# Two routed expert layers around masked attention, with residual additions

A Trainium2 kernel in Tile, and a series of changes to it. Each change is traced through the code, then its result is given.

The kernel normalises 4096 rows, sends each to its two best of eight experts, adds the results back, runs attention over 16 batches, and repeats the expert layer. Each expert layer is cut into three parts: `scatter` places normalised rows in a DRAM scratch `part.x` in tiles of 128 rows per expert, `experts` loads them in groups of `JG`, multiplies them and stores `part.y`, and `combine` gathers and adds the rows to `xs`. Generators interleave this work: `experts_of` runs one part's tiles beside the transfers of another and starts the following part before it returns, and `steps` runs attention by batch and head pair with step tables. The streams of PE, Pool, DVE and Activation keep the order of the code under `tc.manual_schedule`, and tracked accesses to tiles supply the waits. Tile slots come from pools with a fixed `bufs` per tag, and PSUM pools are opened and closed around each phase.

## The inputs

The reference program's inputs, by name, type and shape:

~~~text
L0_attn_x: float32 [16, 256, 128]
L0_attn_WQ: float32 [128, 128]
L0_attn_WK: float32 [128, 128]
L0_attn_WV: float32 [128, 128]
L0_attn_WO: float32 [128, 128]
L0_ffn_gate_w: float32 [8, 128]
L0_ffn_w1: float32 [8, 256, 128]
L0_ffn_w2: float32 [8, 128, 256]
L0_ffn_w3: float32 [8, 256, 128]
~~~

## The kernel

This version passes the check below. Parts that the changes do not touch are left out, as marked.

~~~python
import itertools
from contextlib import ExitStack
from types import SimpleNamespace
import concourse.bass as bass
import concourse.tile as tile
from concourse import mybir
from concourse.bass import ts
from concourse.masks import make_identity
from concourse._compat import with_exitstack
FP = mybir.dt.float32
BF = mybir.dt.bfloat16
I32 = mybir.dt.int32
AF = mybir.ActivationFunctionType
ALU = mybir.AluOpType
AX = mybir.AxisListType
PSUM = bass.MemoryType.PSUM
P = 128
NB, SEQ, D = 16, 256, 128
NH, DK = 16, 8
NE, NHID = 8, 256
NHC = NHID // P
NG = NH // 4
SET = (0, 0, 0, 1)
FROM = ((0,) * 4, (DK,) * 4, (2 * DK,) * 4, (0, 0, DK, DK))
TOP = (24, 25, 26, 27)
BLK = 512
NBLK = NB * SEQ // BLK
TPB = BLK // P
NT = NB * SEQ // P
EPS = 1e-5
HT = NT // 2
JG = 3
NJG = 13
class InTurn:
    def __init__(self, *pools):
        self.pools = itertools.cycle(pools)
    def tile(self, *args, **kwargs):
        return next(self.pools).tile(*args, **kwargs)
class Part:
    def __init__(self, first, blocks, scratch):
        self.first, self.blocks = first, blocks
        self.ht = blocks * TPB
        self.nj = 2 * self.ht + NE - 1
        self.ng = -(-self.nj // JG)
        self.x, self.y = scratch
MASKED = -1e30
@with_exitstack
def macaron_kernel(
    ctx: ExitStack,
    tc: tile.TileContext,
    x: bass.AP,
    wq: bass.AP,
    wk: bass.AP,
    wv: bass.AP,
    wo: bass.AP,
    gate_w: bass.AP,
    w1: bass.AP,
    w3: bass.AP,
    w2: bass.AP,
    out: bass.AP,
):
    nc = tc.nc
    const = ctx.enter_context(tc.tile_pool(name="const", bufs=1))
    xpool = ctx.enter_context(tc.tile_pool(name="xpool", bufs=1))
    tpool = ctx.enter_context(tc.tile_pool(name="tpool", bufs=2))
    work = ctx.enter_context(tc.tile_pool(name="work", bufs=2))
    small = ctx.enter_context(tc.tile_pool(name="small", bufs=6))
    beginning = ExitStack()
    beginning.enter_context(
        tc.manual_schedule(
            engines={
                mybir.EngineType.PE,
                mybir.EngineType.Pool,
                mybir.EngineType.DVE,
                mybir.EngineType.Activation,
            }
        )
    )
    xs = []
    for t in range(NBLK):
        xs.append(xpool.tile([P, TPB, D], FP, tag=f"x{t}", name=f"x{t}"))
    def load_x(*blocks):
        for t in blocks:
            nc.sync.dma_start(
                out=xs[t], in_=x[ts(t, BLK), :].rearrange("(c p) d -> p c d", p=P)
            )
    def scratch(name, blocks):
        rows = Part(0, blocks, (None, None)).nj * P
        return tuple(tc.dram_tile([rows, D], FP, name=f"{name}_{s}") for s in "xy")
    places = [scratch(f"rows{i}", n) for i, n in enumerate((1, 3, 4))]
    ZW = 16
    zeros = const.tile([P, ZW * D], FP)
    nc.vector.memset(zeros, 0.0)
    def clear(i, queue=nc.sync):
        rows = places[i][0].rearrange("(p c) d -> p (c d)", p=P)
        n = rows.shape[1]
        for at in range(0, n, ZW * D):
            w = min(ZW * D, n - at)
            queue.dma_start(out=rows[:, at : at + w], in_=zeros[:, 0:w])
    gw_sb = const.tile([D, NE], FP)
    nc.scalar.dma_start(out=gw_sb, in_=gate_w)
# ... lines 102 to 104 left out
    w13_sb = const.tile([D, NE, 2, NHID], FP)
    w2_sb = const.tile([P, NHC, NE, D], FP)
    w13_f = w13_sb.rearrange("d e w h -> d (e w h)")
    w2_f = w2_sb.rearrange("p c e d -> p (c e d)")
    for n, w in enumerate((w1, w3)):
        nc.sync.dma_start(out=w13_sb[:, :, n, :], in_=w.rearrange("d (e h) -> d e h", h=NHID))
    nc.sync.dma_start(out=w2_sb, in_=w2)
    clear(1)
    load_x(4, 5, 6, 7)
    wq_in = const.tile([D, NG, 4, 32], FP)
    wk_in = const.tile([D, NG, 4, 32], FP)
    wv_sb = const.tile([D, D], FP)
    wo_sb = const.tile([D, D], FP)
    nc.sync.dma_start(out=wq_in.rearrange("d g i c -> d (g i c)"), in_=wq)
    nc.sync.dma_start(out=wk_in.rearrange("d g i c -> d (g i c)"), in_=wk)
    nc.sync.dma_start(out=wv_sb, in_=wv)
    nc.sync.dma_start(out=wo_sb, in_=wo)
    ident = const.tile([P, P], FP)
    make_identity(nc, ident)
    neg_half = const.tile([P, TPB], FP)
    nc.gpsimd.memset(neg_half, -0.5)
    rank = const.tile([P, HT, NE], FP)
    for e in range(NE):
        nc.gpsimd.memset(rank[:, :, e], float(NE - e))
    ones_b = const.tile([P, P], BF)
    nc.vector.memset(ones_b, 1.0)
    before_f = const.tile([P, P], FP)
# ... lines 132 to 141 left out
    before_b = const.tile([P, P], BF)
    nc.vector.tensor_scalar(before_b, before_f, -1.0, None, ALU.add)
    zero8 = const.tile([P, NE], FP)
    nc.vector.memset(zero8, 0.0)
    goes_on = {}
    for blocks in (1, 3, 4):
        n = blocks * TPB
        go = const.tile([P, NE, n], FP, tag=f"goes_on{n}", name=f"goes_on{n}")
# ... lines 150 to 152 left out
    jgrid_i = const.tile([1, NJG * 4, NE], I32)
# ... lines 154 to 156 left out
    jgrid = const.tile([1, NJG * 4, NE], FP)
    nc.vector.tensor_copy(jgrid, jgrid_i)
    logits = const.tile([P, NT, NE], FP)
    placed, mpads, tops, vaugs = [], [], [], []
    def cleared(shape, tag):
        t = const.tile(shape, FP, tag=tag, name=tag)
        names = " ".join("abcd"[: len(shape) - 1])
        nc.scalar.copy(t.rearrange(f"p {names} -> p ({names})"), zeros[:, 0:1024])
        return t
    def value_columns(i):
        vaugs.append(cleared([P, 2, NH, 32], f"vaug{i}"))
    def value_ones(i):
        va = vaugs[i]
        va6 = va.rearrange("p k (j m i) c -> p (k j) m i c", j=2, m=2)
        for m in range(2):
            nc.gpsimd.memset(va6[:, :, m, :, 16 * m + DK], 1.0)
    for i in range(2):
        mpads.append(cleared([P, 2, NG, 4, 32], f"mpad{i}")[:, :, 0 : NG // 2])
        tops.append(const.tile([P, NG, 4, 3], FP, tag=f"top{i}", name=f"top{i}"))
    for i in range(2):
        value_columns(i)
    def moments(t):
        return finished(moments_in_steps(t))
    def finished(steps):
        while True:
            try:
                next(steps)
            except StopIteration as e:
                return e.value
    def moments_in_steps(t):
        xt = xs[t]
        st = small.tile([P, TPB, 6], FP, tag="bnst", name="st")
        mv = small.tile([P, TPB, 2], FP, tag="bnmv", name="mv")
# ... lines 190 to 194 left out
        ve = small.tile([P, TPB], FP, tag="ve", name="ve")
        nc.vector.tensor_scalar(ve, mv[:, :, 1], EPS, None, ALU.add)
        rstd = small.tile([P, TPB], FP, tag="rstd", name="rstd")
        nc.gpsimd.tensor_tensor(rstd, ve, neg_half, ALU.pow)
        return mv, rstd
    def normed_in_steps(t, mv, rstd):
        less = small.tile([P, TPB], FP, tag="less", name="less")
        nc.vector.scalar_tensor_tensor(less, mv[:, :, 0], -1.0, rstd, ALU.mult, ALU.mult)
        yield
        xn = xpool.tile([P, TPB, D], FP, tag=f"xn{t}", name=f"xn{t}")
        for c in range(TPB):
            if c == TPB // 2:
                yield
            nc.scalar.activation(
                xn[:, c, :],
                xs[t][:, c, :],
                AF.Identity,
                scale=rstd[:, c : c + 1],
                bias=less[:, c : c + 1],
            )
        return xn
    def normed_by_scalar(t, mv, rstd, shared=False):
        less = small.tile([P, TPB], FP, tag="less", name="less")
        nc.vector.scalar_tensor_tensor(less, mv[:, :, 0], -1.0, rstd, ALU.mult, ALU.mult)
        xn = xpool.tile([P, TPB, D], FP, tag=f"xn{t}", name=f"xn{t}")
        for c in range(TPB):
            if shared and c >= TPB // 2:
                nc.vector.tensor_scalar(
                    xn[:, c, :],
# ... lines 224 to 226 left out
                    ALU.subtract,
                    ALU.mult,
                )
                continue
# ... lines 231 to 238 left out
    def norm_in_steps(t):
        mv, rstd = yield from moments_in_steps(t)
        yield
        return (yield from normed_in_steps(t, mv, rstd))
    def transposed(t, xn, ps, cuts=1):
        pt = ps.tile([P, BLK], FP, tag="misc", name="pt")
        for c in range(TPB):
            nc.tensor.transpose(pt[:, ts(c, P)], xn[:, c, :], ident)
        xnT = tpool.tile([D, BLK], FP, tag=f"xnT{t % 2}", name=f"xnT{t}")
        for h in range(cuts):
            w = BLK // cuts
            nc.scalar.copy(xnT[:, ts(h, w)], pt[:, ts(h, w)])
        return xnT
    untaken = {}
    def gate_logits(t, xnT, ps, late=False):
        pl = ps.tile([P, TPB, NE], FP, tag="misc", name="pl")
        for c in range(TPB):
            nc.tensor.matmul(
                out=pl[:, c, :], lhsT=xnT[:, ts(c, P)], rhs=gw_sb, start=True, stop=True
            )
        untaken[t] = pl
        if not late:
            take_logits(t)
    def take_logits(t):
        nc.vector.tensor_copy(logits[:, ts(t, TPB), :], untaken.pop(t))
    def route(part, ps):
        return finished(route_in_steps(part, ps))
    def route_in_steps(part, ps, fine=False, placed_at=None):
# ... lines 267 to 269 left out
        def new(name, shape=full, dt=FP, bufs=2):
            if ht in shape:
                at = shape.index(ht)
                big = work.tile(
                    shape[:at] + [HT] + shape[at + 1 :], dt, tag=f"g_{name}", name=name, bufs=bufs
                )
                return big[tuple([slice(None)] * at + [slice(0, ht)])]
            return work.tile(shape, dt, tag=f"g_{name}", name=name, bufs=bufs)
        def over(v):
            return v.unsqueeze(2).to_broadcast(full)
        def first_max(v, n):
            m = new(f"m{n}", [P, ht])
            nc.vector.tensor_reduce(m, v, AX.X, ALU.max)
            r = new(f"r{n}")
            nc.vector.tensor_tensor(r, v, over(m), ALU.is_equal)
            if fine:
                yield
            nc.vector.tensor_tensor(r, r, rank[:, 0:ht, :], ALU.mult)
            rm = new(f"rm{n}", [P, ht])
            nc.vector.tensor_reduce(rm, r, AX.X, ALU.max)
            hot = new(f"hot{n}")
            nc.vector.tensor_tensor(hot, r, over(rm), ALU.is_equal)
            return m, hot
        m1, hot1 = yield from first_max(lg, 1)
        yield
        rest = new("rest")
        nc.vector.scalar_tensor_tensor(rest, hot1, -3.0e38, lg, ALU.mult, ALU.add)
        m2, hot2 = yield from first_max(rest, 2)
        yield
        bf = work.tile([P, NE * HT], BF, tag="g_both", name="both")[:, 0 : NE * ht]
        both = bf.rearrange("p (e t) -> p t e", e=NE)
        nc.vector.tensor_tensor(both, hot1, hot2, ALU.add)
        d = new("d", [P, ht])
        nc.vector.tensor_tensor(d, m2, m1, ALU.subtract)
        yield
        pp = (ps or pools["side"]).tile([P, 2, NE * ht], FP, tag="misc", name="pc")
        for n, w in enumerate((ones_b, before_b)):
            nc.tensor.matmul(out=pp[:, n, :], lhsT=w, rhs=bf, start=True, stop=True)
        sums = work.tile([P, NE * HT], FP, tag="g_sums", name="sums")[:, 0 : NE * ht]
        nc.vector.tensor_tensor_scan(sums, goes_on[ht], pp[:, 0, :], 0.0, ALU.mult, ALU.add)
        ahead = work.tile([P, NE * HT], FP, tag="g_ahead", name="ahead")[:, 0 : NE * ht]
        nc.vector.tensor_tensor(ahead, sums, pp[:, 1, :], ALU.add)
        yield
        count = sums[:, ht - 1 :: ht]
        ci = new("ci", [P, NE], I32)
        nc.vector.tensor_scalar(ci, count, float(P - 1), None, ALU.add)
        nc.vector.tensor_scalar(ci, ci, 7, None, ALU.arith_shift_right)
        nt = new("nt", [P, NE])
        nc.vector.tensor_copy(nt, ci)
        upto = new("upto", [P, NE])
        nc.vector.tensor_tensor_scan(upto, nt, zero8, 0.0, ALU.add, ALU.add)
        base = new("base", [P, NE])
        nc.vector.tensor_tensor(base, upto, nt, ALU.subtract)
        yield
        ex = new("ex", [P, ht])
        nc.scalar.activation(ex, d, AF.Exp)
        row = new("row")
        nc.vector.scalar_tensor_tensor(
            row,
            base.unsqueeze(1).to_broadcast(full),
            float(P),
            ahead.rearrange("p (e t) -> p t e", e=NE),
            ALU.mult,
            ALU.add,
        )
        rows = new("rows", [P, 2, ht])
        pick = new("pick")
        for n, hot in enumerate((hot1, hot2)):
            if fine and n:
                yield
            nc.vector.tensor_tensor(pick, hot, row, ALU.mult)
            nc.vector.tensor_reduce(rows[:, n, :], pick, AX.X, ALU.add)
        rowi = new("rowi", [P, 2, ht], I32, bufs=3)
        nc.vector.tensor_copy(rowi, rows)
        if placed_at is not None:
            placed_at(rowi)
        yield
        grid = [1, part.ng * 4, NE]
        past = work.tile([1, NJG * 4, NE], FP, tag="g_past", name="past")[:, 0 : part.ng * 4, :]
        nc.vector.tensor_tensor(
            past,
            jgrid[:, 0 : part.ng * 4, :],
            upto[0:1, :].unsqueeze(1).to_broadcast(grid),
            ALU.is_ge,
        )
        if fine:
            yield
        ej = work.tile([1, NJG * 4], FP, tag="g_ej", name="ej")[:, 0 : part.ng * 4]
        nc.vector.tensor_reduce(ej, past, AX.X, ALU.add)
        eji = work.tile([1, NJG * 4], I32, tag="g_eji", name="eji", bufs=3)
        nc.vector.tensor_scalar(eji[:, 0 : part.ng * 4], ej, float(NE - 1), None, ALU.min)
        den = new("den", [P, ht])
        nc.vector.tensor_scalar(den, ex, 2.0, 2.0, ALU.mult, ALU.add)
        c = new("c", [P, 2, ht], bufs=3)
        nc.vector.reciprocal(c[:, 0, :], den)
        nc.vector.tensor_tensor(c[:, 1, :], ex, c[:, 0, :], ALU.mult)
        return rowi, eji, c
    def scatter(part, xns, rowi):
        key = f"scatter{groups[0]}"
        groups[0] += 1
        for t in range(part.ht):
            for n in range(2):
                i = nc.gpsimd.indirect_dma_start(
                    out=part.x,
                    out_offset=bass.IndirectOffsetOnAxis(ap=rowi[:, n, t : t + 1], axis=0),
                    in_=xns[part.first + t // TPB][:, t % TPB, :],
                    in_offset=None,
# ... lines 377 to 380 left out
    def apart(i, key):
        tc.declare_no_dep(i.ins, group=key, reason="rows of their own")
        tc.add_to_no_dep_group(key, i.ins)
    def experts(part, eji):
        loaded, xTs, gs, es, ws = {}, {}, {}, {}, {}
        ys = {}
        def tiles(g):
            return min(JG, part.nj - g * JG)
        def load(g):
            xg = work.tile([P, JG, D], FP, tag="xg", name="xg", bufs=3)
            n = tiles(g)
            nc.sync.dma_start(
                out=xg[:, 0:n, :],
                in_=part.x[g * JG * P : (g * JG + n) * P, :].rearrange("(c p) d -> p c d", p=P),
            )
            loaded[g] = xg
        def turn(g):
# ... lines 398 to 404 left out
            px = made.banks.x.tile([P, JG, P], FP, tag="x", name="px")
# ... lines 406 to 408 left out
            xT = work.tile([D, JG, P], FP, tag="xgT", name="xgT", bufs=2)
            nc.scalar.copy(xT[:, 0 : tiles(g), :], px[:, 0 : tiles(g), :])
            xTs[g] = xT
        def weigh(j):
            g, c = divmod(j, JG)
            wt = work.tile([D, 2 * NHC, P], FP, tag="wt", name="wt", bufs=3)
            nc.vector.tensor_copy(
                wt.rearrange("d k h -> d (k h)"),
                w13_f[:, bass.ds(es[g][c] * (2 * NHID), 2 * NHID)],
            )
            ws[j] = wt
        def hidden(j):
            g, c = divmod(j, JG)
            ph = made.banks.h.tile([P, 2, NHC, P], FP, tag="h", name="ph")
# ... lines 423 to 431 left out
            gt = work.tile([P, NHC, P], FP, tag="gt", name="gt", bufs=4)
# ... lines 433 to 437 left out
            return ph
        def gated(j, ph):
            gt = gs[j]
            if made.by_tanh:
                nc.vector.scalar_tensor_tensor(gt, gt, 1.0, ph[:, 0], ALU.add, ALU.mult)
                nc.vector.scalar_tensor_tensor(gt, gt, 0.5, ph[:, 1], ALU.mult, ALU.mult)
            else:
                nc.vector.tensor_tensor(gt, gt, ph[:, 1], ALU.mult)
        def project(j):
            g, c = divmod(j, JG)
            if c == 0:
                ys[g] = made.banks.y.tile([P, JG, D], FP, tag="y", name="py")
            gt = gs.pop(j)
            for hc in range(NHC):
                nc.tensor.matmul(
                    out=ys[g][:, c, :],
                    lhsT=gt[:, hc, :],
                    rhs=w2_f[:, bass.ds(es[g][c] * D + hc * (NE * D), D)],
                    start=(hc == 0),
                    stop=(hc == NHC - 1),
                )
            if c == tiles(g) - 1:
                n = c + 1
                yg = work.tile([P, JG, D], FP, tag="yg", name="yg", bufs=3)
                nc.scalar.copy(yg[:, 0:n, :], ys.pop(g)[:, 0:n, :])
                nc.scalar.dma_start(
                    out=part.y[g * JG * P : (g * JG + n) * P, :].rearrange(
                        "(c p) d -> p c d", p=P
                    ),
                    in_=yg[:, 0:n, :],
                )
        def fetch():
            load(0)
            load(1)
        def begin(banks):
            made.banks = banks
            turn(0)
            weigh(0)
            weigh(1)
            made.begun = True
        def run():
            for j in range(part.nj + 2):
                made.at = j
                ph = hidden(j) if j < part.nj else None
                if j < part.nj and j % JG == 0:
                    g = j // JG
                    if g + 2 < part.ng:
                        load(g + 2)
                    if g + 1 < part.ng:
                        turn(g + 1)
                if j + 2 < part.nj:
                    weigh(j + 2)
                if ph is not None:
                    gated(j, ph)
                if 0 <= j - 2:
                    project(j - 2)
                yield
        made = SimpleNamespace(part=part, fetch=fetch, begin=begin, tiles=run(), begun=False, by_tanh=False)
        return made
    def combine(part, rowi, c, after_block):
        late = []
        def add():
            t, n, yt = late.pop(0)
            b, k = divmod(t, TPB)
            xt = xs[part.first + b]
            nc.vector.scalar_tensor_tensor(
                xt[:, k, :], yt, c[:, n, t : t + 1], xt[:, k, :], ALU.mult, ALU.add
            )
            if k == TPB - 1 and n == 1:
                after_block(part.first + b)
        for t in range(part.ht):
            for n in range(2):
                yt = work.tile([P, D], FP, tag="yt", name="yt", bufs=8)
                nc.gpsimd.indirect_dma_start(
                    out=yt,
                    out_offset=None,
                    in_=part.y,
                    in_offset=bass.IndirectOffsetOnAxis(ap=rowi[:, n, t : t + 1], axis=0),
                )
                late.append((t, n, yt))
                if len(late) > 4:
                    add()
                yield
        while late:
            add()
    tick = const.tile([P, 1], FP)
    def every_other(transfers):
        for _ in transfers:
            yield
            yield
    def psum(stack, name, bufs, side=None):
        return stack.enter_context(tc.tile_pool(name=name, bufs=bufs, space=PSUM, side=side))
    def expert_banks(stack, one, hidden, side=None):
        return SimpleNamespace(
            x=psum(stack, "ps_x", one, side),
            h=psum(stack, "ps_h", hidden, side),
            y=psum(stack, "ps_y", one, side),
        )
    def manual():
        return tc.manual_schedule(
            engines={
                mybir.EngineType.PE,
                mybir.EngineType.Pool,
                mybir.EngineType.DVE,
                mybir.EngineType.Activation,
            }
        )
# ... lines 545 to 555 left out
    ):
        following = None
        def transfer():
            nc.gpsimd.memset(tick, 0.0)
            return next(beside, done)
        done = object()
        with opened or ExitStack() as stack:
            one = 1 if side[1] else 2
            if opened is None:
                banks = expert_banks(stack, one, 3 if side[1] else 4)
            else:
                banks = work.banks
                more = psum(stack, "ps_h2", 2)
                banks.h = InTurn(banks.h, more)
            if side[0]:
                pools["first"], pools["banks"] = psum(stack, "ps_f", 1), side[0]
            if side[1]:
                pools["side"] = psum(stack, "ps_m", side[1])
            stack.enter_context(manual())
            if not work.begun:
                work.fetch()
                work.begin(banks)
            work.banks = banks
            for _ in work.tiles:
                j = work.at
                for _ in range(pulls(j)):
                    next(aside, None)
                for _ in range(rate(j) if j >= 2 else 0):
                    transfer()
                if j == work.part.nj:
                    for _ in aside:
                        pass
                    while ahead and transfer() is not done:
                        pass
                    if then is not None:
                        following = then()
                        following.fetch()
                        following.begin(banks)
            while transfer() is not done:
                pass
        return following
    def attention(after):
        NP = NH // 2
        normed, ahead, xns, routes = {}, {}, {}, []
        qps, kps, qms = {}, {}, {}
        moves = []
        routing = [False]
        def ready(t):
            ahead[t] = yield from norm_in_steps(t)
            yield
        def project(b):
            if b % 2 == 0:
                normed[b // 2] = transposed(b // 2, ahead[b // 2], pools["side"])
                yield
            xT = normed[b // 2][:, ts(b % 2, SEQ)]
            qp = qps[b] = work.tile([P, NG, SEQ], FP, tag="qp", name="qp", bufs=3)
            kp = kps[b] = work.tile([P, 2, SEQ], FP, tag="kp", name="kp", bufs=3)
            def columns(i, pp):
                nc.tensor.matmul(out=pp, lhsT=placed[i], rhs=xT, start=True, stop=True)
            def both():
                pp = pools["side"].tile([P, SEQ], FP, tag="misc", name="ppb")
                columns(2, pp)
                nc.scalar.activation(qp[:, NG - 1, :], pp, AF.Copy, scale=q_own[:, NG - 1 : NG])
                for to, of in ((0, P // 2), (P // 2, 0)):
                    to, of = slice(to, to + P // 2), slice(of, of + P // 2)
                    nc.scalar.activation(
                        kp[to, 1, :], pp[of, :], AF.Identity, bias=k_bias[to, 1:2]
                    )
            pp = pools["side"].tile([P, SEQ], FP, tag="misc", name="ppq")
            columns(0, pp)
            for j in range(NG - 1):
                nc.scalar.activation(qp[:, j, :], pp, AF.Copy, scale=q_own[:, j : j + 1])
            yield
            pp = pools["side"].tile([P, SEQ], FP, tag="misc", name="ppk")
            columns(1, pp)
            nc.scalar.activation(kp[:, 0, :], pp, AF.Identity, bias=k_bias[:, 0:1])
            yield
            both()
            yield
            va = vaugs[b % 3]
            pv = pools["side"].tile([P, 2, D], FP, tag="misc", name="pv")
            for kt in range(2):
                nc.tensor.matmul(
                    out=pv[:, kt, :], lhsT=xT[:, ts(kt, P)], rhs=wv_sb, start=True, stop=True
                )
            va6 = va.rearrange("p k (j m i) c -> p (k j) m i c", j=2, m=2)
            pv6 = pv.rearrange("p k (j m i c) -> p (k j) m i c", j=2, m=2, i=4)
            for m in range(2):
                nc.scalar.copy(va6[:, :, m, :, 16 * m : 16 * m + DK], pv6[:, :, m, :, :])
            yield
# ... lines 646 to 686 left out
        def weights(s):
            pT = work.tile([P, 2, 384], FP, tag="pT", name="pT", bufs=5)
# ... lines 689 to 700 left out
        def scores(b, p):
            s2 = pools["second"].tile([P, 2, 512], FP, tag="w", name="sw") if b >= 0 else None
            s1 = None
            if b + 1 < NB:
                s1 = [pools["first"].tile([P, 512], FP, tag="m", name="sm", bufs=pools["banks"]) for _ in range(2)]
            one = first_scores(b + 1, p ^ 1, s1) if s1 is not None else iter(())
            two = second_scores(b, p, s2) if s2 is not None else iter(())
            for _ in range(2):
                next(one, None)
                next(two, None)
            if s1 is not None:
                maxima(b + 1, p ^ 1, s1)
            return weights(s2) if s2 is not None else None
        def gather_tops(b, jj):
            m, top = mpads[b % 2], tops[b % 2]
            def cols(q):
                return m[:, q, jj, :, TOP[2 * jj] : TOP[2 * jj] + 2].rearrange("p i j -> p j i")
            g = slice(2 * jj, 2 * jj + 2)
            nc.vector.tensor_tensor(cols(1), top[:, g, :, 0], top[:, g, :, 1], ALU.max)
            nc.vector.tensor_copy(cols(0), top[:, g, :, 2])
        def fold(b, jj):
            m = mpads[b % 2]
            if jj == 0:
                qms[b] = work.tile([P, NG, SEQ], FP, tag="qm", name="qm")
            pm = pools["side"].tile([P, SEQ], FP, tag="misc", name="pm")
            for q in range(2):
                nc.tensor.transpose(
                    pm[:, ts(q, P)], m[:, q, jj, :, :].rearrange("p i c -> p (i c)"), ident
                )
            for j in range(2 * jj, 2 * jj + 2):
                nc.vector.scalar_tensor_tensor(
                    qms[b][:, j, :],
                    pm,
                    top_own[:, j : j + 1],
                    qps[b][:, j, :],
                    ALU.mult,
                    ALU.add,
                )
        def values(b, j, pTs, o):
            va = vaugs[b % 3]
            for kt, at, q in ((0, slice(128, 384), slice(0, 256)), (1, slice(0, 128), slice(128, 256))):
                for i in range(4):
                    nc.tensor.matmul(
                        out=o[32 * i : 32 * i + 32, j // 2, q],
                        lhsT=va[:, kt, 4 * j + i, :],
                        rhs=pTs[i // 2][:, i % 2, at],
                        start=(j % 2 == 0 and kt == 0),
                        stop=(j % 2 == 1 and kt == 1),
                    )
        def finish(b, o):
            oT = work.tile([P, 2, SEQ], FP, tag="oT", name="oT")
            nc.scalar.copy(oT, o)
            yield
            pq = pools["side"].tile([P, 2, 2, P], FP, tag="misc", name="pq")
# ... lines 755 to 758 left out
            rc = small.tile([P, 4, 4, 2], FP, tag="rc", name="rc")
            nc.vector.reciprocal(rc, heads[:, :, :, :, DK])
            on = work.tile([P, 2, D], FP, tag="on", name="on")
# ... lines 762 to 770 left out
            pt = pools["side"].tile([D, SEQ], FP, tag="misc", name="pt_o")
            for q in range(2):
                nc.tensor.transpose(pt[:, ts(q, P)], on[:, q, :], ident)
            onT = work.tile([D, SEQ], FP, tag="onT", name="onT")
            nc.scalar.copy(onT, pt)
            yield
            po = pools["side"].tile([P, 2, D], FP, tag="misc", name="po")
            for q in range(2):
                nc.tensor.matmul(
                    out=po[:, q, :], lhsT=onT[:, ts(q, P)], rhs=wo_sb, start=True, stop=True
                )
            xb = xs[b // 2][:, ts(b % 2, 2), :]
            nc.vector.tensor_tensor(xb, xb, po, ALU.add)
            if b % 2:
# ... lines 785 to 787 left out
                yield
                xnT = transposed(t, xn, pools["side"])
                yield
                gate_logits(t, xnT, pools["side"])
                xns[t] = xn
                h = len(routes)
                part = after[h]
                if t == part.first + part.blocks - 1:
                    routing[0] = True
                    yield
                    def move(rowi):
                        moves[0] = itertools.chain(moves[0], scatter(part, xns, rowi))
                    routes.append(
                        (yield from route_in_steps(part, None, True, move))
                    )
                    routing[0] = False
        coming_blocks = [None]
        def opening():
            yield from ready(0)
            for b in range(2):
                yield from project(b)
            coming_blocks[0] = ready(1)
            for _ in range(5):
                next(coming_blocks[0])
                yield
            for p in range(NP):
                scores(-1, p)
                yield
            gather_tops(0, 0)
            yield
            fold(0, 0)
        def steps(transfers, last_batch):
            moves.append(every_other(transfers))
            PROJECT = ((3, 5, 7), (1, 3))
            VALUES = ((4, 7), (4, 7))
            BLOCK = ((), (2, 3, 5, 6, 7))
            ENDED = ((2, 3, 4, 6, 7), (3, 6, 7))
            OLDER = ((), (1, 2, 3, 4, 5))
            ended, older, last = iter(()), iter(()), None
            coming = iter(())
            for b in range(NB):
                odd = b % 2
                valued, coming = coming, project(b + 2) if b + 2 < NB else iter(())
                if odd and b + 3 < NB:
                    coming_blocks[0] = ready((b + 3) // 2)
                o = None
                pTs = []
                next_tile = None
                for p in range(NP):
                    if b == NB - 1 and p in (1, 3):
                        next_tile = last_batch()
                    pTs.append(scores(b, p))
                    next(moves[0], None)
                    if p == 0:
                        gather_tops(b, 1)
                        if last is not None:
                            values(b - 1, NG - 1, *last)
                            older = itertools.chain(older, ended)
                            ended = finish(b - 1, last[1])
                            next(ended)
                    if p == 1:
                        fold(b, 1)
                    if p == 4 and b + 1 < NB:
                        gather_tops(b + 1, 0)
                    if p == 5 and b + 1 < NB:
                        fold(b + 1, 0)
                    if p in PROJECT[odd]:
                        next(coming, None)
                    if p in VALUES[odd]:
                        next(valued, None)
                    if p in ENDED[odd]:
                        next(ended, None)
                    if p in OLDER[odd] or routing[0] or b == NB - 1:
                        next(older, None)
                    if p in BLOCK[odd]:
                        next(coming_blocks[0], None)
                    if next_tile is not None:
                        next_tile()
                    if p and p % 2 == 0:
                        if o is None:
                            o = pools["out"].tile([P, 2, SEQ], FP, tag="o", name="o")
                        values(b, p // 2 - 1, pTs[p - 2 : p], o)
                last = (pTs[NP - 2 :], o)
            values(NB - 1, NG - 1, *last)
            ending = finish(NB - 1, last[1])
            next(ending)
            return itertools.chain(older, ended, ending)
        return opening, steps, routes, moves
    ahead = [Part(0, 1, places[0]), Part(1, 3, places[1]), Part(4, 4, places[2])]
    after = [Part(0, 4, places[2]), Part(4, 3, places[1]), Part(7, 1, places[0])]
    stats, xns, xnTs, routes = {}, {}, {}, []
    def normed(t):
        xns[t] = normed_by_scalar(t, *stats[t])
    with tc.tile_pool(name="ps_first", bufs=8, space=PSUM) as ps:
        def turned(t, cuts=1):
            xnTs[t] = transposed(t, xns[t], ps, cuts)
        def gate(t):
            gate_logits(t, xnTs[t], ps, late=True)
        def some(steps, n):
            for _ in range(n):
                next(steps)
        stats[0] = moments(0)
        m1 = moments_in_steps(1)
        next(m1)
        xns[0] = normed_by_scalar(0, *stats[0], shared=True)
        stats[1] = finished(m1)
        turned(0, 2)
# ... lines 895 to 931 left out
    ident_b = const.tile([P, P], BF)
    mask_f = const.tile([P, P], FP)
    mask_two = const.tile([P, 2, P], BF)
    mask_qk = mask_two.rearrange("p i c -> p (i c)")
    own4 = const.tile([P, 4], FP)
    k_bias = const.tile([P, 2], FP)
    q_own = const.tile([P, NG], FP)
    top_own = const.tile([P, NG], FP)
    def constants():
# ... lines 941 to 969 left out
        w_sb = const.tile([D, 3, 4, 32], FP, tag="w_placed", name="w_placed")
# ... lines 971 to 1001 left out
    def following(moves):
        while True:
            if next(moves[0], 0) is None:
                yield
            elif len(left_routes) == len(after):
                return
            else:
                yield
    def back(part, route, after_block):
        return combine(part, route[0], route[2], after_block)
    def store(t):
        nc.sync.dma_start(
            out=out[ts(t, BLK), :].rearrange("(c p) d -> p c d", p=P), in_=xs[t]
        )
# ... lines 1016 to 1018 left out
    tiles = experts_of(
        tiles,
        second,
        others(),
        (0, 2),
        rate=lambda j: 2,
        then=lambda: experts(ahead[1], routes[1][1]),
    )
    tiles = experts_of(
        tiles,
        scatter(ahead[2], xns, routes[2][0]),
        constants(),
        rate=lambda j: 2,
        then=lambda: experts(ahead[2], routes[2][1]),
    )
    experts_of(
        tiles,
        itertools.chain(back(ahead[0], routes[0], none), back(ahead[1], routes[1], none)),
        opening(),
        (2, 1),
        pulls=lambda j: int(j >= 14),
    )
    left, right = ExitStack(), ExitStack()
    pools["second"] = psum(left, "ps_s", 1, "left")
    pools["out"] = psum(left, "ps_o", 1, "left")
    one = psum(left, "ps_m", 1, "left")
    pools["first"], pools["banks"] = psum(right, "ps_f", 1, "right"), 3
    pools["side"] = InTurn(one, psum(right, "ps_m2", 1, "right"))
    opened = ExitStack()
    behind = []
    def last_batch():
        if not behind:
            right.close()
            pools["side"] = one
            behind.append(experts(after[0], left_routes[0][1]))
            behind[0].by_tanh = True
            behind[0].fetch()
            return None
        behind[0].begin(expert_banks(opened, 1, 2, "right"))
        return lambda: next(behind[0].tiles)
    with manual():
        ending = steps(back(ahead[2], routes[2], none), last_batch)
    left.close()
    behind[0].by_tanh = False
    tiles = experts_of(
        behind[0],
        following(left_moves),
        ending,
        (0, 2),
        rate=lambda j: 2,
        then=lambda: experts(after[1], left_routes[1][1]),
        opened=opened,
    )
    tiles = experts_of(
        tiles,
        back(after[0], left_routes[0], store),
        then=lambda: experts(after[2], left_routes[2][1]),
        ahead=False,
    )
    experts_of(
        tiles,
        back(after[1], left_routes[1], store),
        rate=lambda j: 1 + (j % 3 == 0),
        ahead=False,
    )
    for _ in back(after[2], left_routes[2], store):
        pass
def kernel(**inputs):
# ... lines 1087 to 1089 left out
    def given(name):
        return np.asarray(inputs[f"L0_{name}"])
    def heads(w):
        padded = np.zeros((D, NH, 32), w.dtype)
        padded[:, :, :DK] = w.reshape(D, NH, DK)
        return padded.reshape(D, NH * 32)
# ... lines 1096 to 1108 left out
    for name, a in laid.items():
        a = np.ascontiguousarray(a)
        arrays[f"in_{name}"] = a
        args.append(
            nc.dram_tensor(f"in_{name}", a.shape, mybir.dt.from_np(a.dtype), kind="ExternalInput").ap()
        )
    args.append(nc.dram_tensor("out_y", (NB * SEQ, D), FP, kind="ExternalOutput").ap())
# ... lines 1116 to 1120 left out
~~~

## The check

Each version is built for the chip and then run in the instruction-level simulator with its race detector on. The run must end, and the outputs must be finite and agree with the reference within bounds. A version can fail by a data race (a PSUM bank conflict among them), a semaphore race, a deadlock, NaN or inf, wrong values, a read of memory that it has not written, or a refusal by the build. The simulator fills memory that was never written with NaN and refuses most reads of bytes that still belong to an earlier tile. Tile gives a tile its slot at its first write; tiles of one tag take their slots in the order in which the code first writes them, while other ready work may be reordered; a deadlock over slots is found when the kernel is built.

## Change 1, to the kernel above

~~~diff
--- before.py
+++ after.py
@@ -200,7 +200,6 @@
     def normed_in_steps(t, mv, rstd):
         less = small.tile([P, TPB], FP, tag="less", name="less")
         nc.vector.scalar_tensor_tensor(less, mv[:, :, 0], -1.0, rstd, ALU.mult, ALU.mult)
-        yield
         xn = xpool.tile([P, TPB, D], FP, tag=f"xn{t}", name=f"xn{t}")
         for c in range(TPB):
             if c == TPB // 2:
@@ -301,6 +300,8 @@
         nc.vector.tensor_tensor(both, hot1, hot2, ALU.add)
         d = new("d", [P, ht])
         nc.vector.tensor_tensor(d, m2, m1, ALU.subtract)
+        ex = new("ex", [P, ht])
+        nc.scalar.activation(ex, d, AF.Exp)
         yield
         pp = (ps or pools["side"]).tile([P, 2, NE * ht], FP, tag="misc", name="pc")
         for n, w in enumerate((ones_b, before_b)):
@@ -321,8 +322,6 @@
         base = new("base", [P, NE])
         nc.vector.tensor_tensor(base, upto, nt, ALU.subtract)
         yield
-        ex = new("ex", [P, ht])
-        nc.scalar.activation(ex, d, AF.Exp)
         row = new("row")
         nc.vector.scalar_tensor_tensor(
             row,
@@ -335,14 +334,10 @@
         rows = new("rows", [P, 2, ht])
         pick = new("pick")
         for n, hot in enumerate((hot1, hot2)):
-            if fine and n:
-                yield
             nc.vector.tensor_tensor(pick, hot, row, ALU.mult)
             nc.vector.tensor_reduce(rows[:, n, :], pick, AX.X, ALU.add)
         rowi = new("rowi", [P, 2, ht], I32, bufs=3)
         nc.vector.tensor_copy(rowi, rows)
-        if placed_at is not None:
-            placed_at(rowi)
         yield
         grid = [1, part.ng * 4, NE]
         past = work.tile([1, NJG * 4, NE], FP, tag="g_past", name="past")[:, 0 : part.ng * 4, :]
@@ -807,7 +802,7 @@
             for b in range(2):
                 yield from project(b)
             coming_blocks[0] = ready(1)
-            for _ in range(5):
+            for _ in range(3):
                 next(coming_blocks[0])
                 yield
             for p in range(NP):
@@ -818,11 +813,11 @@
             fold(0, 0)
         def steps(transfers, last_batch):
             moves.append(every_other(transfers))
-            PROJECT = ((3, 5, 7), (1, 3))
-            VALUES = ((4, 7), (4, 7))
-            BLOCK = ((), (2, 3, 5, 6, 7))
-            ENDED = ((2, 3, 4, 6, 7), (3, 6, 7))
-            OLDER = ((), (1, 2, 3, 4, 5))
+            PROJECT = ((3, 5, 6, 7), (1, 3, 7))
+            VALUES = (1, 3)
+            BLOCK = ((0,), (3, 6, 7))
+            ENDED = ((2, 3, 4, 6, 7), (2, 3, 4))
+            OLDER = ((), (0, 4, 5, 6))
             ended, older, last = iter(()), iter(()), None
             coming = iter(())
             for b in range(NB):
@@ -834,7 +829,7 @@
                 pTs = []
                 next_tile = None
                 for p in range(NP):
-                    if b == NB - 1 and p in (1, 3):
+                    if b == NB - 1 and p == 0:
                         next_tile = last_batch()
                     pTs.append(scores(b, p))
                     next(moves[0], None)
@@ -851,14 +846,14 @@
                         gather_tops(b + 1, 0)
                     if p == 5 and b + 1 < NB:
                         fold(b + 1, 0)
-                    if p in PROJECT[odd]:
-                        next(coming, None)
-                    if p in VALUES[odd]:
-                        next(valued, None)
                     if p in ENDED[odd]:
                         next(ended, None)
                     if p in OLDER[odd] or routing[0] or b == NB - 1:
                         next(older, None)
+                    if p in PROJECT[odd]:
+                        next(coming, None)
+                    if p == VALUES[odd]:
+                        next(valued, None)
                     if p in BLOCK[odd]:
                         next(coming_blocks[0], None)
                     if next_tile is not None:
@@ -1047,13 +1042,11 @@
     opened = ExitStack()
     behind = []
     def last_batch():
-        if not behind:
-            right.close()
-            pools["side"] = one
-            behind.append(experts(after[0], left_routes[0][1]))
-            behind[0].by_tanh = True
-            behind[0].fetch()
-            return None
+        right.close()
+        pools["side"] = one
+        behind.append(experts(after[0], left_routes[0][1]))
+        behind[0].by_tanh = True
+        behind[0].fetch()
         behind[0].begin(expert_banks(opened, 1, 2, "right"))
         return lambda: next(behind[0].tiles)
     with manual():
~~~

The change drops the `placed_at(rowi)` call and some yields from `route_in_steps` and `normed_in_steps`, computes `ex` earlier, retimes the step tables in `steps`, and runs `last_batch` once, at `p == 0`. Two things are to be checked: whether every `after` part's rows are scattered into `part.x` before `experts` loads them, and whether no tile of the `right` pools is still needed when `right.close()` runs.

The `after` parts are routed by `route_in_steps(part, None, True, move)`, and `move` holds the only printed line that starts their scatter: `moves[0] = itertools.chain(moves[0], scatter(part, xns, rowi))`. With `placed_at(rowi)` gone, nothing calls `move`, and `moves[0]` carries only `every_other(transfers)`. The routing still returns `rowi`, `eji` and `c`.

So `experts(after[0], left_routes[0][1])` loads the `part.x` of `places[2]`. `ahead[2]` uses the same scratch, and its last writer is `scatter(ahead[2], xns, routes[2][0])`: first-layer rows of blocks 4 to 7, placed by another routing. `combine` gathers by the new `rowi` and adds those experts' results to blocks 0 to 3. Each load has an ordered writer, so the run ends with finite numbers.

At `right.close()`, `b` is 15, so `b + 1 < NB` is false and `scores` takes nothing from `pools["first"]`; `pools["side"] = one` sends later tiles to the left pool. The unscattered rows alone make the output values wrong.

Verdict: it gives wrong values.

Result: the version gave wrong values.

~~~text
output 0 (16, 256, 128): relative error 2.731e-01 (under 2e-2 is asked for); farthest at (3, 159, 63): -1.324051856994629 for 0.35321053862571716
~~~

## Change 2, to the kernel above

~~~diff
--- before.py
+++ after.py
@@ -31,6 +31,7 @@
 HT = NT // 2
 JG = 3
 NJG = 13
+SPARE = 3
 class InTurn:
     def __init__(self, *pools):
         self.pools = itertools.cycle(pools)
@@ -40,8 +41,10 @@
     def __init__(self, first, blocks, scratch):
         self.first, self.blocks = first, blocks
         self.ht = blocks * TPB
-        self.nj = 2 * self.ht + NE - 1
+        self.most = 2 * self.ht + NE - 1
+        self.nj = self.most - SPARE
         self.ng = -(-self.nj // JG)
+        self.grid = -(-self.most // JG)
         self.x, self.y = scratch
 MASKED = -1e30
 @with_exitstack
@@ -85,7 +88,7 @@
                 out=xs[t], in_=x[ts(t, BLK), :].rearrange("(c p) d -> p c d", p=P)
             )
     def scratch(name, blocks):
-        rows = Part(0, blocks, (None, None)).nj * P
+        rows = Part(0, blocks, (None, None)).most * P
         return tuple(tc.dram_tile([rows, D], FP, name=f"{name}_{s}") for s in "xy")
     places = [scratch(f"rows{i}", n) for i, n in enumerate((1, 3, 4))]
     ZW = 16
@@ -344,20 +347,22 @@
         if placed_at is not None:
             placed_at(rowi)
         yield
-        grid = [1, part.ng * 4, NE]
-        past = work.tile([1, NJG * 4, NE], FP, tag="g_past", name="past")[:, 0 : part.ng * 4, :]
+        n = part.grid * 4
+        grid = [1, n, NE]
+        past = work.tile([1, NJG * 4, NE], FP, tag="g_past", name="past")[:, 0:n, :]
         nc.vector.tensor_tensor(
             past,
-            jgrid[:, 0 : part.ng * 4, :],
+            jgrid[:, 0:n, :],
             upto[0:1, :].unsqueeze(1).to_broadcast(grid),
             ALU.is_ge,
         )
         if fine:
             yield
-        ej = work.tile([1, NJG * 4], FP, tag="g_ej", name="ej")[:, 0 : part.ng * 4]
+        ej = work.tile([1, NJG * 4], FP, tag="g_ej", name="ej")[:, 0:n]
         nc.vector.tensor_reduce(ej, past, AX.X, ALU.add)
-        eji = work.tile([1, NJG * 4], I32, tag="g_eji", name="eji", bufs=3)
-        nc.vector.tensor_scalar(eji[:, 0 : part.ng * 4], ej, float(NE - 1), None, ALU.min)
+        eji = work.tile([1, NJG * 4 + 1], I32, tag="g_eji", name="eji", bufs=3)
+        nc.vector.tensor_scalar(eji[:, 0:n], ej, float(NE - 1), None, ALU.min)
+        nc.vector.tensor_copy(eji[:, NJG * 4 : NJG * 4 + 1], upto[0:1, NE - 1 : NE])
         den = new("den", [P, ht])
         nc.vector.tensor_scalar(den, ex, 2.0, 2.0, ALU.mult, ALU.add)
         c = new("c", [P, 2, ht], bufs=3)
@@ -466,6 +471,60 @@
                     ),
                     in_=yg[:, 0:n, :],
                 )
+        def rest():
+            counted = nc.values_load(
+                eji[0:1, NJG * 4 : NJG * 4 + 1],
+                min_val=0,
+                max_val=part.most,
+                skip_runtime_bounds_check_because="tiles are counted by the routing",
+            )
+            banks = made.banks
+            with tc.If(counted > part.nj):
+                for j in range(part.nj, part.most):
+                    at = 4 * (j // JG) + j % JG
+                    _, (e,) = nc.values_load_multi_w_load_instructions(
+                        eji[0:1, at : at + 1],
+                        engines=[mybir.EngineType.PE, mybir.EngineType.DVE],
+                        min_val=0,
+                        max_val=NE - 1,
+                        skip_runtime_bounds_check_because="the values are held within the experts",
+                    )
+                    rows = slice(j * P, (j + 1) * P)
+                    xg = work.tile([P, JG, D], FP, tag="xg", name="xg", bufs=3)
+                    nc.sync.dma_start(out=xg[:, 0, :], in_=part.x[rows, :])
+                    px = banks.x.tile([P, JG, P], FP, tag="x", name="px")
+                    nc.tensor.transpose(px[:, 0, :], xg[:, 0, :], ident)
+                    xT = work.tile([D, JG, P], FP, tag="xgT", name="xgT", bufs=2)
+                    nc.scalar.copy(xT[:, 0, :], px[:, 0, :])
+                    wt = work.tile([D, 2 * NHC, P], FP, tag="wt", name="wt", bufs=3)
+                    nc.vector.tensor_copy(
+                        wt.rearrange("d k h -> d (k h)"),
+                        w13_f[:, bass.ds(e * (2 * NHID), 2 * NHID)],
+                    )
+                    ph = banks.h.tile([P, 2, NHC, P], FP, tag="h", name="ph")
+                    for k in range(2 * NHC):
+                        nc.tensor.matmul(
+                            out=ph[:, k // NHC, k % NHC, :],
+                            lhsT=wt[:, k, :],
+                            rhs=xT[:, 0, :],
+                            start=True,
+                            stop=True,
+                        )
+                    gt = work.tile([P, NHC, P], FP, tag="gt", name="gt", bufs=4)
+                    nc.scalar.activation(gt, ph[:, 0], AF.Silu)
+                    nc.vector.tensor_tensor(gt, gt, ph[:, 1], ALU.mult)
+                    py = banks.y.tile([P, JG, D], FP, tag="y", name="py")
+                    for hc in range(NHC):
+                        nc.tensor.matmul(
+                            out=py[:, 0, :],
+                            lhsT=gt[:, hc, :],
+                            rhs=w2_f[:, bass.ds(e * D + hc * (NE * D), D)],
+                            start=(hc == 0),
+                            stop=(hc == NHC - 1),
+                        )
+                    yg = work.tile([P, JG, D], FP, tag="yg", name="yg", bufs=3)
+                    nc.scalar.copy(yg[:, 0, :], py[:, 0, :])
+                    nc.scalar.dma_start(out=part.y[rows, :], in_=yg[:, 0, :])
         def fetch():
             load(0)
             load(1)
@@ -492,7 +551,9 @@
                 if 0 <= j - 2:
                     project(j - 2)
                 yield
-        made = SimpleNamespace(part=part, fetch=fetch, begin=begin, tiles=run(), begun=False, by_tanh=False)
+        made = SimpleNamespace(
+            part=part, fetch=fetch, begin=begin, tiles=run(), rest=rest, begun=False, by_tanh=False
+        )
         return made
     def combine(part, rowi, c, after_block):
         late = []
@@ -591,6 +652,7 @@
                         following = then()
                         following.fetch()
                         following.begin(banks)
+            work.rest()
             while transfer() is not done:
                 pass
         return following
~~~

The change runs `SPARE` fewer expert tiles unconditionally in each part and handles the last three, one at a time, in a new `rest` under `tc.If(counted > part.nj)`. Two things are to be checked: whether all of `part.y` that the gather in `combine` reads is written when the branch is skipped, and whether `rest` can get `xg`, `xgT` and `wt` slots while the following part's tiles hold theirs.

`counted` is `upto[0:1, NE - 1 : NE]`, the number of tiles in use, and each expert's rows lie in its own tiles from `base` on, so every index in `rowi` is under `counted * 128`. With the branch skipped, those rows are in the first `part.nj` tiles, which `project` stores. The gather reads only the rows named, so this place holds.

`xg` has `bufs=3`, and the `tc.If` body writes three `xg` tiles, one per `j`. A conditional body is scheduled as one unit and begins only with its slots free, so it needs all three. Before `work.rest()`, `following.fetch()` gave `load(0)` and `load(1)` a slot each; `turn(0)` returns one. The other waits for `turn(1)`, which the following part's `run` issues at `j == 0`, behind the block: its `px` comes from a PSUM pool that the next `experts_of` opens on banks of the closed pools, which the block uses.

The block waits for the third slot, that slot for `turn(1)`, and `turn(1)` for the block. `wt` is short too, two of three being held by `weigh(0)` and `weigh(1)`, but `xg` is the body's first write.

Verdict: it deadlocks.

Result: the version deadlocked.

~~~text
DeadlockException: Deadlock detected!
Tile xg_1055 (needed by I-1050, BassTileConditionalBlock from kernel.py::482) is waiting for a slot of tag 'xg' (without tag= or offset=, a tile's tag is its name) of pool 'work' (bufs=3); only 1 of that tag's slots is held (by xg_1016), but this control-flow block can't start until as many are free as its body uses.
If the tiles on a line above must be live at the same time, raise bufs= for their tag or give some of them another tag.
  line 1178, in kernel: with tile.TileContext(nc) as tc:
~~~

## Change 3, to the kernel above

~~~diff
--- before.py
+++ after.py
@@ -31,6 +31,7 @@
 HT = NT // 2
 JG = 3
 NJG = 13
+SPARE = 3
 class InTurn:
     def __init__(self, *pools):
         self.pools = itertools.cycle(pools)
@@ -40,8 +41,10 @@
     def __init__(self, first, blocks, scratch):
         self.first, self.blocks = first, blocks
         self.ht = blocks * TPB
-        self.nj = 2 * self.ht + NE - 1
+        self.most = 2 * self.ht + NE - 1
+        self.nj = self.most - SPARE
         self.ng = -(-self.nj // JG)
+        self.grid = -(-self.most // JG)
         self.x, self.y = scratch
 MASKED = -1e30
 @with_exitstack
@@ -85,7 +88,7 @@
                 out=xs[t], in_=x[ts(t, BLK), :].rearrange("(c p) d -> p c d", p=P)
             )
     def scratch(name, blocks):
-        rows = Part(0, blocks, (None, None)).nj * P
+        rows = Part(0, blocks, (None, None)).most * P
         return tuple(tc.dram_tile([rows, D], FP, name=f"{name}_{s}") for s in "xy")
     places = [scratch(f"rows{i}", n) for i, n in enumerate((1, 3, 4))]
     ZW = 16
@@ -111,6 +114,11 @@
     nc.sync.dma_start(out=w2_sb, in_=w2)
     clear(1)
     load_x(4, 5, 6, 7)
+    for _, y in places:
+        nc.sync.dma_start(
+            out=y[y.shape[0] - SPARE * P :, :].rearrange("(p c) d -> p (c d)", p=P),
+            in_=zeros[:, 0 : SPARE * D],
+        )
     wq_in = const.tile([D, NG, 4, 32], FP)
     wk_in = const.tile([D, NG, 4, 32], FP)
     wv_sb = const.tile([D, D], FP)
@@ -344,20 +352,22 @@
         if placed_at is not None:
             placed_at(rowi)
         yield
-        grid = [1, part.ng * 4, NE]
-        past = work.tile([1, NJG * 4, NE], FP, tag="g_past", name="past")[:, 0 : part.ng * 4, :]
+        n = part.grid * 4
+        grid = [1, n, NE]
+        past = work.tile([1, NJG * 4, NE], FP, tag="g_past", name="past")[:, 0:n, :]
         nc.vector.tensor_tensor(
             past,
-            jgrid[:, 0 : part.ng * 4, :],
+            jgrid[:, 0:n, :],
             upto[0:1, :].unsqueeze(1).to_broadcast(grid),
             ALU.is_ge,
         )
         if fine:
             yield
-        ej = work.tile([1, NJG * 4], FP, tag="g_ej", name="ej")[:, 0 : part.ng * 4]
+        ej = work.tile([1, NJG * 4], FP, tag="g_ej", name="ej")[:, 0:n]
         nc.vector.tensor_reduce(ej, past, AX.X, ALU.add)
-        eji = work.tile([1, NJG * 4], I32, tag="g_eji", name="eji", bufs=3)
-        nc.vector.tensor_scalar(eji[:, 0 : part.ng * 4], ej, float(NE - 1), None, ALU.min)
+        eji = work.tile([1, NJG * 4 + 1], I32, tag="g_eji", name="eji", bufs=3)
+        nc.vector.tensor_scalar(eji[:, 0:n], ej, float(NE - 1), None, ALU.min)
+        nc.vector.tensor_copy(eji[:, NJG * 4 : NJG * 4 + 1], upto[0:1, NE - 1 : NE])
         den = new("den", [P, ht])
         nc.vector.tensor_scalar(den, ex, 2.0, 2.0, ALU.mult, ALU.add)
         c = new("c", [P, 2, ht], bufs=3)
@@ -466,6 +476,66 @@
                     ),
                     in_=yg[:, 0:n, :],
                 )
+        def rest():
+            counted = nc.values_load(
+                eji[0:1, NJG * 4 : NJG * 4 + 1],
+                min_val=0,
+                max_val=part.most,
+                skip_runtime_bounds_check_because="tiles are counted by the routing",
+            )
+            banks = made.banks
+            few = range(part.nj, part.most)
+            rows = slice(part.nj * P, part.most * P)
+            with tc.If(counted > part.nj):
+                xg = work.tile([P, JG, D], FP, tag="xg", name="xg", bufs=3)
+                nc.sync.dma_start(
+                    out=xg, in_=part.x[rows, :].rearrange("(c p) d -> p c d", p=P)
+                )
+                px = banks.x.tile([P, JG, P], FP, tag="x", name="px")
+                for c in range(SPARE):
+                    nc.tensor.transpose(px[:, c, :], xg[:, c, :], ident)
+                xT = work.tile([D, JG, P], FP, tag="xgT", name="xgT", bufs=2)
+                nc.scalar.copy(xT, px)
+                wt = work.tile([D, SPARE, 2 * NHC, P], FP, tag="w_rest", name="w_rest", bufs=1)
+                py = banks.y.tile([P, JG, D], FP, tag="y", name="py")
+                for c, j in enumerate(few):
+                    at = 4 * (j // JG) + j % JG
+                    _, (e,) = nc.values_load_multi_w_load_instructions(
+                        eji[0:1, at : at + 1],
+                        engines=[mybir.EngineType.PE, mybir.EngineType.DVE],
+                        min_val=0,
+                        max_val=NE - 1,
+                        skip_runtime_bounds_check_because="the values are held within the experts",
+                    )
+                    nc.vector.tensor_copy(
+                        wt[:, c].rearrange("d k h -> d (k h)"),
+                        w13_f[:, bass.ds(e * (2 * NHID), 2 * NHID)],
+                    )
+                    ph = banks.h.tile([P, 2, NHC, P], FP, tag="h", name="ph")
+                    for k in range(2 * NHC):
+                        nc.tensor.matmul(
+                            out=ph[:, k // NHC, k % NHC, :],
+                            lhsT=wt[:, c, k, :],
+                            rhs=xT[:, c, :],
+                            start=True,
+                            stop=True,
+                        )
+                    gt = work.tile([P, NHC, P], FP, tag="gt", name="gt", bufs=4)
+                    nc.scalar.activation(gt, ph[:, 0], AF.Silu)
+                    nc.vector.tensor_tensor(gt, gt, ph[:, 1], ALU.mult)
+                    for hc in range(NHC):
+                        nc.tensor.matmul(
+                            out=py[:, c, :],
+                            lhsT=gt[:, hc, :],
+                            rhs=w2_f[:, bass.ds(e * D + hc * (NE * D), D)],
+                            start=(hc == 0),
+                            stop=(hc == NHC - 1),
+                        )
+                yg = work.tile([P, JG, D], FP, tag="yg", name="yg", bufs=3)
+                nc.scalar.copy(yg, py)
+                nc.scalar.dma_start(
+                    out=part.y[rows, :].rearrange("(c p) d -> p c d", p=P), in_=yg
+                )
         def fetch():
             load(0)
             load(1)
@@ -492,7 +562,9 @@
                 if 0 <= j - 2:
                     project(j - 2)
                 yield
-        made = SimpleNamespace(part=part, fetch=fetch, begin=begin, tiles=run(), begun=False, by_tanh=False)
+        made = SimpleNamespace(
+            part=part, fetch=fetch, begin=begin, tiles=run(), rest=rest, begun=False, by_tanh=False
+        )
         return made
     def combine(part, rowi, c, after_block):
         late = []
@@ -591,6 +663,7 @@
                         following = then()
                         following.fetch()
                         following.begin(banks)
+            work.rest()
             while transfer() is not done:
                 pass
         return following
~~~

The change makes each part's last three expert tiles conditional in a new `rest`, which loads and stores them together, and zeroes the last `SPARE * P` rows of each `y` scratch beforehand. Two things are to be checked: whether the unconditional tiles and the zeroed rows together cover all of `part.y` that `combine` reads, and whether `rest` finds `xg`, `xgT` and `w_rest` space beside the following part's tiles.

`part.nj` is `part.most - SPARE`: 12, 28 and 36 tiles of 15, 31 and 39. `project` stores every group up to `tiles(g)`, so rows 0 to `part.nj * 128` are written without condition. The new DMA zeroes the last `SPARE * P`, 384 rows, of each `y`. Together they cover all `part.most * P` rows, and a skipped branch means `counted <= part.nj`, so `rowi` names only rows of stored tiles. For the largest part, the highest index in `eji` is 4 * 12 + 2 = 50, below the 52 columns filled, and column 52 holds the count.

The `tc.If` body writes one `xg`, one `xgT` and one `w_rest`. `following.fetch()` takes two of three `xg` slots, leaving one even before `turn(0)` returns its own. `following.begin(banks)` holds one of two `xgT` slots. `w_rest` has its own tag, which no line outside `rest` writes, so the following part's `wt` tiles do not compete. The loop's three `gt` tiles fit in four slots, since `project` has popped every earlier one. In PSUM the following part holds no `h` or `y` tile yet, and the copy in `turn(0)` frees its `x` tile, so the body's three `h` tiles (of three or four slots) and its one `x` and one `y` tile fit too. The block can start.

Verdict: it passes the check.

Result: the version passed the check.

## Change 4, on top of change 3

~~~diff
--- before.py
+++ after.py
@@ -114,11 +114,6 @@
     nc.sync.dma_start(out=w2_sb, in_=w2)
     clear(1)
     load_x(4, 5, 6, 7)
-    for _, y in places:
-        nc.sync.dma_start(
-            out=y[y.shape[0] - SPARE * P :, :].rearrange("(p c) d -> p (c d)", p=P),
-            in_=zeros[:, 0 : SPARE * D],
-        )
     wq_in = const.tile([D, NG, 4, 32], FP)
     wk_in = const.tile([D, NG, 4, 32], FP)
     wv_sb = const.tile([D, D], FP)
@@ -507,35 +502,42 @@
                         max_val=NE - 1,
                         skip_runtime_bounds_check_because="the values are held within the experts",
                     )
+                    rows = slice(j * P, (j + 1) * P)
+                    xg = work.tile([P, JG, D], FP, tag="xg", name="xg", bufs=3)
+                    nc.sync.dma_start(out=xg[:, 0, :], in_=part.x[rows, :])
+                    px = banks.x.tile([P, JG, P], FP, tag="x", name="px")
+                    nc.tensor.transpose(px[:, 0, :], xg[:, 0, :], ident)
+                    xT = work.tile([D, JG, P], FP, tag="xgT", name="xgT", bufs=2)
+                    nc.scalar.copy(xT[:, 0, :], px[:, 0, :])
+                    wt = work.tile([D, 2 * NHC, P], FP, tag="wt", name="wt", bufs=3)
                     nc.vector.tensor_copy(
-                        wt[:, c].rearrange("d k h -> d (k h)"),
+                        wt.rearrange("d k h -> d (k h)"),
                         w13_f[:, bass.ds(e * (2 * NHID), 2 * NHID)],
                     )
                     ph = banks.h.tile([P, 2, NHC, P], FP, tag="h", name="ph")
                     for k in range(2 * NHC):
                         nc.tensor.matmul(
                             out=ph[:, k // NHC, k % NHC, :],
-                            lhsT=wt[:, c, k, :],
-                            rhs=xT[:, c, :],
+                            lhsT=wt[:, k, :],
+                            rhs=xT[:, 0, :],
                             start=True,
                             stop=True,
                         )
                     gt = work.tile([P, NHC, P], FP, tag="gt", name="gt", bufs=4)
                     nc.scalar.activation(gt, ph[:, 0], AF.Silu)
                     nc.vector.tensor_tensor(gt, gt, ph[:, 1], ALU.mult)
+                    py = banks.y.tile([P, JG, D], FP, tag="y", name="py")
                     for hc in range(NHC):
                         nc.tensor.matmul(
-                            out=py[:, c, :],
+                            out=py[:, 0, :],
                             lhsT=gt[:, hc, :],
                             rhs=w2_f[:, bass.ds(e * D + hc * (NE * D), D)],
                             start=(hc == 0),
                             stop=(hc == NHC - 1),
                         )
-                yg = work.tile([P, JG, D], FP, tag="yg", name="yg", bufs=3)
-                nc.scalar.copy(yg, py)
-                nc.scalar.dma_start(
-                    out=part.y[rows, :].rearrange("(c p) d -> p c d", p=P), in_=yg
-                )
+                    yg = work.tile([P, JG, D], FP, tag="yg", name="yg", bufs=3)
+                    nc.scalar.copy(yg[:, 0, :], py[:, 0, :])
+                    nc.scalar.dma_start(out=part.y[rows, :], in_=yg[:, 0, :])
         def fetch():
             load(0)
             load(1)
~~~

The change removes the zeroing of the `y` tails and makes the loop in `rest` load, transpose, weigh and store each tile separately, leaving the earlier joint load and transposes in place. Two things are to be checked: whether all of `part.y` that the gather in `combine` reads is written when the branch is skipped, and whether the loop's `xg`, `xgT`, `wt` and `y` tiles can all get slots.

`rowi` is built from `base` and `ahead`, so its indices stay under `counted * 128`. When `counted > part.nj` is false they fall in the first `part.nj` tiles, whose rows `project` stores unconditionally. The gather touches only named rows, so removing the zeroed tails leaves no unwritten row to be read.

The `tc.If` body now writes `xg` four times: the joint load that was kept, then one per pass of the three-pass loop. The tag has `bufs=3`, and a conditional body is placed as one unit that starts only with the slots it uses free, here all three. Ahead of `work.rest()`, `following.fetch()` has written `load(0)` and `load(1)`. `turn(0)` frees the first; the second is held until `turn(1)`.

`turn(1)` belongs to the following part's `run`, whose PSUM tiles come from pools that the next `experts_of` opens on banks of the closed pools, which this block uses, so it starts after this block. The block therefore waits for a slot that only work behind it can free. `wt` has the same lack, with `weigh(0)` and `weigh(1)` holding two of three, but the joint `xg` load is the body's first write.

Verdict: it deadlocks.

Result: the version deadlocked.

~~~text
DeadlockException: Deadlock detected!
Tile xg_1051 (needed by I-1050, BassTileConditionalBlock from kernel.py::484) is waiting for a slot of tag 'xg' (without tag= or offset=, a tile's tag is its name) of pool 'work' (bufs=3); only 1 of that tag's slots is held (by xg_1016), but this control-flow block can't start until as many are free as its body uses.
If the tiles on a line above must be live at the same time, raise bufs= for their tag or give some of them another tag.
  line 1191, in kernel: with tile.TileContext(nc) as tc:
~~~
